# A change to a kernel

A Trainium2 kernel in raw Bass. Each change is traced through the code before it is run; then its result is given, and at the end why.

## The inputs

From the reference program:

~~~python
kernel_name = 'mk_prb_d1_jaxref_r4_2e98cc'
~~~

The reference program's inputs, by name, type and shape:

~~~text
L0_attn_x: float32 [4, 1024, 256]
L0_attn_Wq: float32 [256, 256]
L0_attn_bq: float32 [256]
L0_attn_Wk: float32 [256, 256]
L0_attn_bk: float32 [256]
L0_attn_Wv: float32 [256, 256]
L0_attn_bv: float32 [256]
L0_ffn_Wg: float32 [16, 256]
L0_ffn_We_gate: float32 [16, 128, 256]
L0_ffn_We_up: float32 [16, 128, 256]
L0_ffn_We_down: float32 [16, 256, 128]
L0_ffn_Ws_gate: float32 [512, 256]
L0_ffn_Ws_up: float32 [512, 256]
L0_ffn_Ws_down: float32 [256, 512]
L0_ffn_Wsg: float32 [1, 256]
~~~

## The kernel

This version passes the check below. Parts that the changes do not touch are left out, as marked.

~~~python
from contextlib import ExitStack
import numpy as np
import concourse.bass as bass
from concourse import mybir
F32 = mybir.dt.float32
F32R = mybir.dt.float32r
BF16 = mybir.dt.bfloat16
I32 = mybir.dt.int32
U32 = mybir.dt.uint32
ALU = mybir.AluOpType
ACT = mybir.ActivationFunctionType
X = mybir.AxisListType.X
P = 128
NB, NT, D = 4, 1024, 256
TILES = NB * NT // P
BT = NT // P
KD = D // P
NE, HID = 16, 128
SH = 512
SJ = SH // P
TOPK = 2
CT = 4
CHUNK = CT * P
NCH = TILES // CT
BLOCKS = TOPK * TILES + NE
PAIRS = BLOCKS // 2
RC = NE + 2
EPS = 1e-5
XR = 4
KEEP = 4
XF = 4
BANK = 512
HI, LO = 0, 1
PASSES = ((HI, HI), (HI, LO), (LO, HI))
def shape_constants():
    p = np.arange(P)
    col = np.arange(TILES * NE)
    j, e = p // NE, p % NE
    before = [(e[:, None] == col[None, :] % NE) & (P // NE * c + j[:, None] < col[None, :] // NE)
              for c in range(TILES * NE // P)]
    bf = np.concatenate([
        (p[:, None] < p[None, :]),
        np.ones((P, 2), bool),
        (e[:, None] == np.arange(NE)[None, :]),
        *before,
    ], axis=1).astype(np.float32)
    f = np.concatenate([
        np.eye(P, dtype=np.float32),
        np.tile(np.arange(NE, dtype=np.float32), (P, 1)),
        np.tile((np.arange(NE)[None, :] <= np.arange(NE)[:, None]).reshape(-1).astype(np.float32), (P, 1)),
        np.tile(np.arange(BLOCKS, dtype=np.float32), (P, 1)),
    ], axis=1)
    return f, bf
ORDER = [*range(6), *range(12, NE), *range(8, 12), 6, 7]
QT = TILES // 4
PER = P // NE
def plan():
    steps, held, unsplit, unscattered = [], [], list(range(NE)), list(range(KEEP))
    known = {"slots": False, "blocks": False}
    def hidden_held():
        while held:
            steps.append(("hidden", *held.pop(0)))
    def expert_next(c, j):
        if not unsplit:
            return
        expert = ORDER[unsplit[0]]
# ... lines 67 to 70 left out
        elif expert >= 12:
            now = known["blocks"]
        elif expert >= 8:
            now = c >= 6 and not unscattered
        else:
            now = c == NCH - 1 and j > 1
        if now:
            steps.append(("expert_split", unsplit.pop(0)))
    def up(c, j):
        steps.append(("gate_up", c, j))
        held.append((c, j))
        if j == 0 and KEEP <= c + 1 < NCH:
            steps.append(("tokens_normed", c + 1))
        if (c, j) == (0, 1):
            steps.append(("tokens_in", 1))
        if j >= 2 or (c, j) == (0, 1):
            hidden_held()
        if c > 0:
            expert_next(c, j)
    def down(c, m):
        steps.append(("down", c, m))
        if m == 1:
            if c + 2 < NCH:
                steps.append(("tokens_in", c + 2))
                if known["slots"]:
                    steps.append(("scatter", c + 2))
                    if unscattered:
                        steps.append(("scatter", unscattered.pop(0)))
            hidden_held()
    shared = []
    for c in range(NCH):
# ... lines 102 to 104 left out
        shared += [(up, c, j) for j in range(2, SJ)]
    def shared_next():
        part, c, n = shared.pop(0)
        part(c, n)
    def normed_root(*chunks):
        steps.append(("root", *chunks))
        steps.append(("invert", *chunks))
# ... lines 112 to 114 left out
    steps += [("pair_norm", 0), ("pair_norm", 1)]
    for g in range(TILES // 2 + 1):
        if g < TILES // 2:
            steps.append(("pair_turn", g))
        if g == 0:
            steps += [("expert_load", 0), ("expert_load", 1), ("zero_table",)]
        if g == 2:
            steps += [("tokens_in", 0), ("shared_weights", 2), ("shared_weights", 3)]
        if g == 3:
# ... lines 124 to 145 left out
    steps += [("ranks",), ("slot_sums",)]
    shared_next()
    steps.append(("slots",))
    steps += [("scatter", unscattered.pop(0)), ("scatter", unscattered.pop(0))]
    known["slots"] = True
    for _ in range(6):
        shared_next()
    steps += [("experts_of_blocks",), ("pair_scores",)]
    known["blocks"] = True
    while shared:
        shared_next()
    assert not unscattered and not unsplit
    steps += [("blk_load", b) for b in range(XR)]
    steps += [("blk_turn", 0), ("blk_turn", 1), ("down", NCH - 1, 0), ("down", NCH - 1, 1), ("qkv_load",)]
    beside = {5: ("qkv_split", 0), 6: ("qkv_split", 1), 9: ("qkv_split", 2), 12: ("batch_load", 0, 0),
# ... lines 161 to 176 left out
    def unit(b, u):
        return ("turns" if u < 2 else "values" if u in (4, 5) else "heads", b, u)
# ... lines 179 to 200 left out
class Places:
    def __init__(self, steps):
        self.nth, seen = {}, {}
        for step in steps:
            seen[step[0]] = self.nth[step] = seen.get(step[0], 0) + 1
        self.before, in_bank = {}, {}
        ring, turn, summed = 0, 0, False
        for step in steps:
# ... lines 209 to 213 left out
            elif kind == "tokens_in":
                banks = [(("turn", (turn + 1 + k) % 2), (*step, k)) for k in range(KD)]
                turn += KD
            elif kind == "blk_turn":
                banks = [(("turn", step[1] % 2), step)]
            elif kind == "first_turn":
                banks = [(("turn", step[2]), step)]
# ... lines 221 to 233 left out
    def turned(w):
        return w.T.reshape(-1, P, w.shape[0]).transpose(1, 0, 2)
# ... lines 236 to 245 left out
def build(nc, x, bq, bk, bv, Wqkv, Wr, We, Ws, const_f, const_b, out):
    steps = plan()
    places = Places(steps)
    nth, before = places.nth, places.before
    ctx = ExitStack()
    with ctx:
        top = [(nc.sbuf_base + 63) // 64 * 64]
        def region(nbytes):
            at = top[0]
            top[0] += (nbytes + 31) // 32 * 32
            assert top[0] <= nc.sbuf_usable_end, top[0]
            return at
        def at(name, off, shape, dt=F32):
            return nc.alloc_sbuf_tensor_at(name, shape, dt, offset=off)
        def own(name, shape, dt=F32):
            size = 4 if dt in (F32, F32R, I32, U32) else 2
            return at(name, region(size * int(np.prod(shape[1:]))), shape, dt)
        acc = own("acc", [P, TILES, D])
        EWC = 3 * D
        PART = 4 * KD * NT
# ... lines 266 to 277 left out
        stage_e = at("stage_e", r_st, [P, 2, EWC])
        def place_of(expert):
            return r_ew + expert * 2 * EWC * 4
        xTf = at("xTf", place_of(4), [P, XF, BANK])
        xn_r = at("xn_r", place_of(6), [P, XF, 2, D])
        xn_keep = at("xn_keep", place_of(8), [P, KEEP * CT, D])
# ... lines 284 to 288 left out
        blk_tmp = at("blk_tmp", place_of(14), [P, BLOCKS, NE])
        cb_before = at("cb_before", place_of(15), [P, TILES * NE // P, TILES * NE], BF16)
        slot_tmp = at("slot_tmp", place_of(15) + 4096, [P, TILES, NE])
        blk_x = at("blk_x", r_xn, [P, XR, 2, D])
        blk_xT = at("blk_xT", r_xt, [P, 2, 2, 2 * KD * P], F32R)
        blk_sil = at("blk_sil", r_h, [P, 2, 2, HID])
        blk_h = at("blk_h", r_h + 2048, [P, 2, 2, HID])
# ... lines 296 to 307 left out
        probs_f = at("probs_f", r_h, [P, 2, NT])
        v_f = at("v_f", r_h + 8192, [P, CT, D])
        rows_y = at("rows_y", r_xn, [P, 2, 2, D])
        cf = own("cf", [P, P + NE + NE * NE + BLOCKS])
        ident = cf[:, 0:P]
        iota_e = cf[:, P:P + NE]
        tri_e = cf[:, P + NE:P + NE + NE * NE]
        iota_b = cf[:, P + NE + NE * NE:P + NE + NE * NE + BLOCKS]
        cb = own("cb", [P, P + 2 + NE], BF16)
        earlier = cb[:, 0:P]
        ones = cb[:, P:P + 1]
        same_e = cb[:, P + 2:P + 2 + NE]
        CB = P + 2 + NE
# ... lines 321 to 333 left out
        score = own("score", [P, 3, TILES])
        slotf = own("slotf", [P, TOPK, TILES])
        slot = own("slot", [P, TOPK, TILES], U32)
        nblk_i = own("nblk_i", [P, 2, NE], I32)
        nblk = own("nblk", [P, 3, NE])
        blk_f = own("blk_f", [P, BLOCKS])
        blk_e = own("blk_e", [P, BLOCKS], I32)
# ... lines 341 to 345 left out
        rsum = own("rsum", [P, 2])
        stage_qkv = [at("stage_q", r_xr, [P, KD * D]), at("stage_k", r_xr + 4 * KD * D, [P, KD * D]),
                     at("stage_v", r_xn + 2 * D * 4 * XR, [P, KD * D])]
        zero = own("zero", [P, D])
        ps = ctx.enter_context(nc.psum_tensor("ps", [P, 8, BANK], F32))
        xtab = nc.dram_tensor("xtab", (BLOCKS * P, D), F32, kind="Internal").ap()
        ytab = nc.dram_tensor("ytab", (BLOCKS * P, D), F32, kind="Internal").ap()
        x_t = x.rearrange("(i p) d -> p i d", p=P)
        out_t = out.rearrange("(i p) d -> p i d", p=P)
        SCALE = float(D) ** -0.5
        def sem(name):
            return ctx.enter_context(nc.semaphore(name))
# ... lines 358 to 362 left out
        qkv_loaded = [sem(f"qkv_loaded{n}") for n in range(3)]
        xr_loaded = [sem("xr_loaded"), sem("xr_second_loaded")]
        blk_loaded = [sem(f"blk_loaded{n}") for n in range(XR)]
        zero_made, table_zeroed = sem("zero_made"), sem("table_zeroed")
        scattered = {name: [sem(f"scattered_{name}{n}") for n in range(CT)] for name in ("even", "odd", "kept")}
        y_stored = [sem(f"y_stored{n}") for n in range(XR)]
        gathered = [sem(f"gathered{n}") for n in range(2)]
        out_stored = sem("out_stored")
        stats, moments_made, var_made, root_made, inverted = (
            sem(n) for n in ("stats", "moments_made", "var_made", "root_made", "inverted"))
        pair_normed_v, pair_normed_a, tokens_normed = sem("pair_normed_v"), sem("pair_normed_a"), sem("tokens_normed")
        turned, xTf_copied, logits_made, logits_copied = (
            sem(n) for n in ("turned", "xTf_copied", "logits_made", "logits_copied"))
        tops, top_index, tanh_made, scored = sem("tops"), sem("top_index"), sem("tanh_made"), sem("scored")
        routed, routed_pe = sem("routed"), sem("routed_pe")
        shared_hi, shared_lo, expert_hi, expert_lo = (
            sem(n) for n in ("shared_hi", "shared_lo", "expert_hi", "expert_lo"))
        xT_hi, xT_lo = sem("xT_hi"), sem("xT_lo")
        gate, up, silu, hidden, hT_hi, hT_lo, downed, shared_added = (
            sem(n) for n in ("gate", "up", "silu", "hidden", "hT_hi", "hT_lo", "downed", "shared_added"))
        blk_turned, blk_xT_hi, blk_xT_lo, blk_gu, blk_silu, blk_hidden, blk_h_turned, blk_hT_hi, blk_hT_lo, blk_downed = (
            sem(n) for n in ("blk_turned", "blk_xT_hi", "blk_xT_lo", "blk_gu", "blk_silu", "blk_hidden", "blk_h_turned",
                             "blk_hT_hi", "blk_hT_lo", "blk_downed"))
# ... lines 386 to 393 left out
        TURNS = nth[("pair_turn", TILES // 2 - 1)] + KD * NCH
        ROUTED = {"ek": 2, "gap": 3, "hot": 6, "totals": 7, "summed": 14, "slots": 19, "blocks": 22}
        Y_LAST = 16 * (PAIRS // XR)
        KEPT_LAST = 16 * TOPK * KEEP
        turn_count, at_turn = 0, {}
        for step in steps:
            turn_count += {"pair_turn": 1, "tokens_in": KD}.get(step[0], 0)
            at_turn[step] = turn_count
        def inverse_of(c):
            return 5 * min(c, KEEP) + 4
        def xbT_turn(b, u, k):
            return (b * 2 + u) * KD + k + 1
        def spread_of(c):
            if c < KEEP:
                return scattered["kept"], KEPT_LAST
            return scattered["odd" if c % 2 else "even"], 16 * TOPK * ((c - KEEP) // 2 + 1)
        def pair_tile(g, n):
            return xn_keep[:, 2 * g + n, :] if 2 * g < KEEP * CT else xn_r[:, g % XF, n, :]
        def chunk_tile(c, n):
            if c < KEEP:
                return xn_keep[:, CT * c + n, :]
            return xn[:, n, :] if c % 2 == 0 else xn_r[:, n // 2, n % 2, :]
        def chunks_of(chunks):
            return slice(CT * chunks[0], CT * chunks[-1] + CT)
        def down_bank(c, m):
            return 6 + before[("down", c, m)][0]
        def sync_program(e):
            def load_x(c):
                e.dma_start(acc[:, CT * c:CT * c + CT, :], x_t[:, CT * c:CT * c + CT, :]).then_inc(x_loaded[c], 16)
            def load_shared(n):
                cols = slice(n * KD * SH, (n + 1) * KD * SH)
                e.dma_start(stage_s[:, cols], Ws[:, cols]).then_inc(shared_loaded[n], 16)
            def load_expert(n):
                e.dma_start(stage_e[:, n % 2, :], We[ORDER[n]]).then_inc(expert_loaded[n % 2], 16)
# ... lines 428 to 433 left out
            for c in range(4, NCH):
                load_x(c)
            e.dma_start(cf[:, P:], const_f[:, P:]).then_inc(const_f_loaded, 16)
            e.dma_start(cb[:, :], const_b[:, 0:CB]).then_inc(const_b_loaded, 16)
            e.dma_start(cb_before[:, :, :], const_b[:, CB:].rearrange("p (c n) -> p c n", n=TILES * NE)).then_inc(
                const_b_loaded, 16)
            for n, b in enumerate((bq, bk)):
                e.dma_start(bqk[:, n, :], b.rearrange("(k p) -> p k", p=P),
                            allow_slow_non_contiguous=True).then_inc(bias_loaded, 16)
            e.dma_start(bvb[:, :], bass.AP(tensor=bv.tensor, offset=bv.offset, ap=[[0, P], [1, D]])).then_inc(
                bias_loaded, 16)
            for kind, *a in steps:
                if kind == "expert_load":
                    load_expert(a[0])
                elif kind == "zero_table":
                    rows = BLOCKS * P // 4
                    e.wait_ge(zero_made, 1)
                    for n in range(4):
                        e.dma_start(xtab[n * rows:(n + 1) * rows, :].rearrange("(p r) d -> p r d", p=P),
                                    zero[:, :].unsqueeze(1).to_broadcast([P, rows // P, D])).then_inc(table_zeroed, 16)
                elif kind == "expert_split" and a[0] + 2 < NE:
                    e.wait_ge(expert_lo, a[0] + 1)
                    load_expert(a[0] + 2)
                elif kind == "blk_load":
                    b, q = a[0], a[0] % XR
                    if b == 0:
                        for c in (NCH - 2, NCH - 1, 0):
                            sems, value = spread_of(c)
                            for n in range(CT):
                                e.wait_ge(sems[n], value)
                        e.wait_ge(turned, TURNS)
                    if b == 2:
                        e.wait_ge(expert_lo, NE)
                    if b >= XR:
                        e.wait_ge(blk_turned, b - XR + 1)
                    e.dma_start(blk_x[:, q, :, :],
                                xtab[b * 2 * P:(b + 1) * 2 * P, :].rearrange("(n p) d -> p n d", p=P)).then_inc(
                        blk_loaded[q], 16)
                elif kind == "qkv_load":
                    e.wait_ge(downed, 4 * NCH)
                    for n in range(3):
                        e.dma_start(stage_qkv[n][:, :], Wqkv[:, n, :]).then_inc(qkv_loaded[n], 16)
                elif kind == "blk_down":
                    b, y = a[0], a[0] % XR
                    e.wait_ge(y_copied_a if b % 2 else y_copied_v, b // 2 + 1)
                    e.dma_start(ytab[b * 2 * P:(b + 1) * 2 * P, :].rearrange("(n p) d -> p n d", p=P),
                                blk_y[:, y, :, :]).then_inc(y_stored[y], 16)
# ... lines 481 to 493 left out
                elif kind == "finish":
                    i = a[0]
                    e.wait_ge(moe_added, TOPK * (i + 1))
                    e.dma_start(out_t[:, i, :], acc[:, i, :]).then_inc(out_stored, 16)
            e.wait_ge(out_stored, 16 * TILES)
        def pool_program(e):
            e.memset(zero[:, :], 0.0).then_inc(zero_made, 1)
            for kind, *a in steps:
                if kind == "scatter":
                    c = a[0]
                    sems, _ = spread_of(c)
                    if c == 0:
                        e.wait_ge(routed, ROUTED["slots"])
                        e.wait_ge(table_zeroed, 64)
                        e.wait_ge(pair_normed_v, KEEP * CT // 2)
                        e.wait_ge(pair_normed_a, KEEP * CT // 2)
                    if c >= KEEP:
                        e.wait_ge(tokens_normed, CT * (c - KEEP + 1))
                    for n in range(CT):
                        for k in range(TOPK):
                            e.indirect_dma_start(
                                out=xtab,
                                out_offset=bass.IndirectOffsetOnAxis(ap=slot[:, k, CT * c + n:CT * c + n + 1], axis=0),
                                in_=chunk_tile(c, n), in_offset=None, bounds_check=BLOCKS * P - 1,
                                oob_is_err=True).then_inc(sems[n], 16)
                elif kind == "gather":
                    i, r = a[0], a[0] % 2
                    if i == 0:
                        for s in y_stored:
                            e.wait_ge(s, Y_LAST)
                        e.wait_ge(blk_turned, PAIRS)
                    if i >= 2:
                        e.wait_ge(moe_added, TOPK * (i - 1))
                    for k in range(TOPK):
                        e.indirect_dma_start(
                            out=rows_y[:, r, k, :], out_offset=None, in_=ytab,
                            in_offset=bass.IndirectOffsetOnAxis(ap=slot[:, k, i:i + 1], axis=0),
                            bounds_check=BLOCKS * P - 1, oob_is_err=True).then_inc(gathered[r], 16)
        def tensor_program(e):
            def product(dst, stationary, moving, done, steps=KD):
                n, total = 0, steps * len(PASSES)
                for k in range(steps):
                    for p, q in PASSES:
                        ins = e.matmul(dst, stationary(p, k), moving(q, k), start=(n == 0), stop=(n == total - 1))
                        n += 1
                ins.then_inc(done, 1)
            def turn(dst, srcs, done):
                for n, s in enumerate(srcs):
                    ins = e.transpose(dst[:, n * P:(n + 1) * P], s, ident)
                ins.then_inc(done, 1)
            def turn_bank(who):
                bank, prev = before[who]
                if prev is None:
                    pass
                elif prev[0] == "pair_turn":
                    e.wait_ge(xTf_copied, nth[prev])
                elif prev[0] == "tokens_in":
                    e.wait_ge(xT_lo, KD * (nth[prev[:2]] - 1) + prev[2] + 1)
                elif prev[0] == "blk_turn":
                    e.wait_ge(blk_xT_lo, nth[prev])
                elif prev[0] == "first_turn":
                    e.wait_ge(xbT_lo, xbT_turn(0, *prev[1:]))
                return bank
            def ring_banks(who):
# ... lines 558 to 562 left out
                elif prev[0] == "turns":
                    e.wait_ge(xbT_lo, xbT_turn(*prev[1:], KD - 1))
                elif prev[0] == "heads":
                    e.wait_ge(head_lo, 2 * nth[prev])
# ... lines 567 to 571 left out
            def batch_turn(b, u, k, bank):
                t = xr[min(b, u)]
                turn(ps[:, bank, :], [t[:, n, k * P:(k + 1) * P] for n in range(CT)], xb_turned)
            expert_of = {}
            def weights(b, n, part, c0, width):
                return expert_w[:, bass.ds(expert_of[2 * b + n], 1), part, c0:c0 + width].rearrange("p a c -> p (a c)")
            for kind, *a in steps:
# ... lines 579 to 641 left out
                elif kind == "counts":
                    e.wait_ge(const_b_loaded, 32)
                    e.wait_ge(routed, ROUTED["hot"])
                    for n in range(TILES // PER):
                        ins = e.matmul(ps[:, 7, n:n + 1], hot[:, 2, n * PER:(n + 1) * PER, :], ones, start=True, stop=True)
                    ins.then_inc(routed_pe, 1)
                elif kind == "ranks":
                    e.wait_ge(shared_added, 2 * sum(1 for s in steps[:steps.index(("ranks",))] if s[0] == "down"))
                    e.matmul(ps[:, 6, :], earlier, hot[:, 2, :, :], start=True, stop=False)
                    e.wait_ge(routed, ROUTED["totals"])
                    for n in range(TILES // PER):
                        e.matmul(ps[:, 6, :], tot_b[:, n, :], cb_before[:, n, :], start=False,
                                 stop=(n == TILES // PER - 1))
                    for n in range(TILES // PER):
                        ins = e.matmul(ps[:, 7, 16:16 + NE], tot_b[:, n, :], same_e, start=(n == 0),
                                       stop=(n == TILES // PER - 1))
                    ins.then_inc(routed_pe, 1)
                elif kind == "blk_turn":
                    b, q = a[0], a[0] % XR
                    e.wait_ge(blk_loaded[q], 16 * (b // XR + 1))
                    bank = turn_bank(("blk_turn", b))
                    turn(ps[:, bank, :], [blk_x[:, q, n, k * P:(k + 1) * P] for n in range(2) for k in range(KD)],
                         blk_turned)
                elif kind == "blk_gate_up":
                    b, r = a[0], a[0] % 2
                    if b == 0:
                        e.wait_ge(routed, ROUTED["blocks"])
                        e.wait_ge(expert_lo, NE)
                        e.wait_ge(hidden, SJ * NCH)
                    if b % 2 == 0:
                        _, values = nc.values_load_multi_w_load_instructions(
# ... lines 673 to 772 left out
        def scalar_program(e):
            def copied(hi, src, done):
                e.activation(hi, src, ACT.Copy).then_inc(done, 1)
            e.dma_start(ident, const_f[:, 0:P]).then_inc(ident_loaded, 16)
            e.dma_start(router[:, :, :], Wr).then_inc(router_loaded, 16)
            e.wait_ge(zero_made, 1)
            e.activation(root_table[:, :], zero[:, 0:1], ACT.Sqrt)
            for kind, *a in steps:
                if kind == "root":
                    ts = chunks_of(a)
                    e.wait_ge(var_made, nth[("root", *a)])
                    e.activation(root_var[:, ts], var_q[:, ts], ACT.Sqrt).then_inc(root_made, 1)
                elif kind == "pair_norm":
                    g = a[0]
                    j = 2 * g + 1
                    e.wait_ge(inverted, inverse_of(j // CT) + 1)
                    if 2 * g >= KEEP * CT:
                        e.wait_ge(turned, at_turn[("pair_turn", g - XF)])
                    e.activation(pair_tile(g, 1), acc[:, j, :], ACT.Identity, bias=negm[:, j:j + 1],
                                 scale=rstd[:, j:j + 1]).then_inc(pair_normed_a, 1)
                elif kind == "pair_turn":
                    g = a[0]
                    e.wait_ge(turned, at_turn[("pair_turn", g)])
                    if g >= XF:
                        e.wait_ge(logits_made, g - XF + 1)
                    copied(xTf[:, g % XF, :], ps[:, before[("pair_turn", g)][0], :], xTf_copied)
                elif kind == "best_experts":
# ... lines 800 to 831 left out
                elif kind == "expert_split":
# ... lines 833 to 835 left out
                    if expert == 4:
                        e.wait_ge(logits_made, TILES // 2)
                        e.wait_ge(turned, at_turn[("pair_turn", TILES // 2 - 1)])
                    elif expert == 12:
                        e.wait_ge(routed, ROUTED["blocks"])
                        e.wait_ge(scored, 4)
                    elif expert == 13:
                        e.wait_ge(tanh_made, 5)
                    elif expert == 8:
                        for s in scattered["kept"]:
                            e.wait_ge(s, KEPT_LAST)
                    elif expert == 6:
                        e.wait_ge(turned, TURNS)
                        for s in scattered["odd"]:
                            e.wait_ge(s, spread_of(NCH - 1)[1])
                    copied(expert_w[:, expert, HI, :], stage_e[:, n % 2, :], expert_hi)
                elif kind == "pair_scores":
                    e.wait_ge(routed, ROUTED["gap"])
                    e.activation(score[:, 0, :], gap[:, :], ACT.Tanh, scale=0.5).then_inc(tanh_made, 1)
                elif kind == "blk_turn":
                    b, r = a[0], a[0] % 2
                    e.wait_ge(blk_turned, b + 1)
                    if b < 2:
                        e.wait_ge(up, SJ * NCH)
                    else:
                        e.wait_ge(blk_gu, 2 * (b - 1))
# ... lines 862 to 946 left out
        def vector_program(e):
            def remainder(lo, src, hi, done):
                e.tensor_tensor(lo, src, hi.bitcast(F32), ALU.subtract).then_inc(done, 1)
            def normed(dst, src, i, done):
                e.tensor_scalar(dst, src, moments[:, i, 0:1], rstd[:, i:i + 1], ALU.subtract, ALU.mult).then_inc(done, 1)
            for kind, *a in steps:
# ... lines 953 to 964 left out
                elif kind == "invert":
# ... lines 966 to 971 left out
                    e.wait_ge(inverted, 5 * n - 3)
                    e.tensor_tensor(std[:, ts], quotient[:, ts], root_var[:, ts], ALU.add).then_inc(inverted, 1)
                    e.wait_ge(inverted, 5 * n - 2)
                    e.reciprocal(rstd[:, ts], std[:, ts]).then_inc(inverted, 1)
                    e.wait_ge(inverted, 5 * n - 1)
                    e.scalar_tensor_tensor(out=negm[:, ts], in0=moments[:, ts, 0], scalar=-1.0, in1=rstd[:, ts],
                                           op0=ALU.mult, op1=ALU.mult).then_inc(inverted, 1)
                elif kind == "pair_norm":
                    g = a[0]
                    i = 2 * g
                    e.wait_ge(inverted, inverse_of(i // CT))
                    if i >= KEEP * CT:
                        e.wait_ge(turned, at_turn[("pair_turn", g - XF)])
                    normed(pair_tile(g, 0), acc[:, i, :], i, pair_normed_v)
                elif kind == "best_experts":
                    q = a[0]
                    qs = slice(q * QT, (q + 1) * QT)
# ... lines 989 to 997 left out
                    e.wait_ge(tanh_made, q + 1)
                    e.tensor_scalar(score[:, 2, qs], score[:, 2, qs], 0.5, 0.5, ALU.mult, ALU.add).then_inc(scored, 1)
                elif kind == "tokens_normed":
                    c = a[0]
                    for n in range(CT):
                        i = CT * c + n
                        if n == 0 and c == KEEP + 1:
                            e.wait_ge(turned, at_turn[("pair_turn", TILES // 2 - 1)])
                        elif n == 0 and c > KEEP + 1:
                            e.wait_ge(turned, at_turn[("tokens_in", c - 2)])
                        if c > KEEP + 1:
                            sems, value = spread_of(c - 2)
                            e.wait_ge(sems[n], value)
                        normed(chunk_tile(c, n), acc[:, i, :], i, tokens_normed)
                elif kind == "tokens_in":
                    c = a[0]
# ... lines 1014 to 1017 left out
                elif kind == "shared_weights":
                    n = a[0]
                    cols = slice(n * BANK, (n + 1) * BANK)
                    e.wait_ge(shared_hi, nth[("shared_weights", n)])
                    remainder(shared_w[:, LO, cols], stage_s[:, cols], shared_w[:, HI, cols], shared_lo)
                elif kind == "gate_up":
# ... lines 1024 to 1067 left out
                elif kind == "slot_sums":
# ... lines 1069 to 1084 left out
                    e.scalar_tensor_tensor(
                        out=slot_tmp[:, :, :], in0=nblk[:, 2, :].unsqueeze(1).to_broadcast([P, TILES, NE]),
                        scalar=float(P), in1=ps[:, 6, :].rearrange("p (t n) -> p t n", n=NE), op0=ALU.mult,
                        op1=ALU.add).then_inc(routed, 1)
                elif kind == "slots":
                    at = ROUTED["summed"]
                    blk2 = blk_tmp[:, 0:TILES, :]
                    for k in range(TOPK):
                        e.wait_ge(routed, at + 2 * k)
                        e.tensor_tensor(blk2, slot_tmp[:, :, :], hot[:, k, :, :], ALU.mult).then_inc(routed, 1)
                        e.wait_ge(routed, at + 2 * k + 1)
                        e.tensor_reduce(slotf[:, k, :], blk2, X, ALU.add).then_inc(routed, 1)
                    e.wait_ge(routed, at + 2 * TOPK)
                    e.tensor_copy(slot[:, :, :], slotf[:, :, :]).then_inc(routed, 1)
                elif kind == "experts_of_blocks":
                    at = ROUTED["slots"]
                    e.wait_ge(routed, at)
                    e.tensor_tensor(blk_tmp[:, :, :], nblk[:, 1, :].unsqueeze(1).to_broadcast([P, BLOCKS, NE]),
                                    iota_b.unsqueeze(2).to_broadcast([P, BLOCKS, NE]), ALU.is_le).then_inc(routed, 1)
                    e.wait_ge(routed, at + 1)
                    e.tensor_reduce(blk_f[:, :], blk_tmp[:, :, :], X, ALU.add).then_inc(routed, 1)
                    e.wait_ge(routed, at + 2)
                    e.tensor_scalar(blk_e[:, :], blk_f[:, :], float(NE - 1), None, ALU.min).then_inc(routed, 1)
                elif kind == "pair_scores":
                    e.wait_ge(tanh_made, 5)
                    e.tensor_scalar(score[:, 1, :], score[:, 0, :], -0.5, 0.5, ALU.mult, ALU.add).then_inc(scored, 1)
                    e.wait_ge(scored, 5)
                    e.tensor_scalar(score[:, 0, :], score[:, 0, :], 0.5, 0.5, ALU.mult, ALU.add).then_inc(scored, 1)
                elif kind == "blk_turn":
                    b, r = a[0], a[0] % 2
# ... lines 1115 to 1229 left out
def kernel(**inputs):
# ... lines 1231 to 1237 left out
    cf, cb = shape_constants()
# ... lines 1239 to 1243 left out
    for name, a in given.items():
        arrays[f"in_{name}"] = a
        args.append(nc.dram_tensor(f"in_{name}", a.shape, mybir.dt.from_np(a.dtype), kind="ExternalInput").ap())
    args.append(nc.dram_tensor("out_0", (NB * NT, D), F32, kind="ExternalOutput").ap())
# ... lines 1248 to 1251 left out
~~~

## The check

Each version is built for the chip and then run in the instruction-level simulator with its race detector on. The run must end, and the outputs must be finite and agree with the reference within bounds. A version can fail by a data race, a semaphore race, a deadlock, NaN or inf, wrong values, a read of memory that it has not written, or a refusal by the build. The simulator fills memory that was never written with NaN and refuses most reads of bytes that still belong to an earlier tile.

## Change 1, to the kernel above

~~~diff
--- before.py
+++ after.py
@@ -5,6 +5,7 @@
 F32 = mybir.dt.float32
 F32R = mybir.dt.float32r
 BF16 = mybir.dt.bfloat16
+F16 = mybir.dt.float16
 I32 = mybir.dt.int32
 U32 = mybir.dt.uint32
 ALU = mybir.AluOpType
@@ -30,6 +31,9 @@
 KEEP = 4
 XF = 4
 BANK = 512
+MAPPED = 4
+MAPS = TILES // MAPPED
+MIDDLE = TILES * P // 2
 HI, LO = 0, 1
 PASSES = ((HI, HI), (HI, LO), (LO, HI))
 def shape_constants():
@@ -48,14 +52,15 @@
         np.eye(P, dtype=np.float32),
         np.tile(np.arange(NE, dtype=np.float32), (P, 1)),
         np.tile((np.arange(NE)[None, :] <= np.arange(NE)[:, None]).reshape(-1).astype(np.float32), (P, 1)),
-        np.tile(np.arange(BLOCKS, dtype=np.float32), (P, 1)),
+        np.tile(np.arange(P, dtype=np.float32), (P, 1)),
+        (P * np.arange(TILES)[None, :] + p[:, None] - MIDDLE).astype(np.float32),
     ], axis=1)
     return f, bf
 ORDER = [*range(6), *range(12, NE), *range(8, 12), 6, 7]
 QT = TILES // 4
 PER = P // NE
 def plan():
-    steps, held, unsplit, unscattered = [], [], list(range(NE)), list(range(KEEP))
+    steps, held, unsplit, unmapped = [], [], list(range(NE)), list(range(MAPS))
     known = {"slots": False, "blocks": False}
     def hidden_held():
         while held:
@@ -71,7 +76,7 @@
         elif expert >= 12:
             now = known["blocks"]
         elif expert >= 8:
-            now = c >= 6 and not unscattered
+            now = c >= 6 and not unmapped
         else:
             now = c == NCH - 1 and j > 1
         if now:
@@ -92,10 +97,6 @@
         if m == 1:
             if c + 2 < NCH:
                 steps.append(("tokens_in", c + 2))
-                if known["slots"]:
-                    steps.append(("scatter", c + 2))
-                    if unscattered:
-                        steps.append(("scatter", unscattered.pop(0)))
             hidden_held()
     shared = []
     for c in range(NCH):
@@ -115,9 +116,9 @@
     steps += [("pair_norm", 0), ("pair_norm", 1)]
     for g in range(TILES // 2 + 1):
         if g < TILES // 2:
-            steps.append(("pair_turn", g))
+            steps += [("pair_turn", g), ("rows_store", g)]
         if g == 0:
-            steps += [("expert_load", 0), ("expert_load", 1), ("zero_table",)]
+            steps += [("expert_load", 0), ("expert_load", 1)]
         if g == 2:
             steps += [("tokens_in", 0), ("shared_weights", 2), ("shared_weights", 3)]
         if g == 3:
@@ -146,15 +147,23 @@
     steps += [("ranks",), ("slot_sums",)]
     shared_next()
     steps.append(("slots",))
-    steps += [("scatter", unscattered.pop(0)), ("scatter", unscattered.pop(0))]
+    steps.append(("slot_parts",))
     known["slots"] = True
-    for _ in range(6):
+    for n in range(6):
         shared_next()
+        if n % 2:
+            steps.append(("rows_map", unmapped.pop(0)))
     steps += [("experts_of_blocks",), ("pair_scores",)]
     known["blocks"] = True
     while shared:
-        shared_next()
-    assert not unscattered and not unsplit
+        for _ in range(2):
+            if shared:
+                shared_next()
+        if unmapped:
+            steps.append(("rows_map", unmapped.pop(0)))
+            if not unmapped:
+                steps.append(("rows_known",))
+    assert not unmapped and not unsplit
     steps += [("blk_load", b) for b in range(XR)]
     steps += [("blk_turn", 0), ("blk_turn", 1), ("down", NCH - 1, 0), ("down", NCH - 1, 1), ("qkv_load",)]
     beside = {5: ("qkv_split", 0), 6: ("qkv_split", 1), 9: ("qkv_split", 2), 12: ("batch_load", 0, 0),
@@ -214,6 +223,9 @@
             elif kind == "tokens_in":
                 banks = [(("turn", (turn + 1 + k) % 2), (*step, k)) for k in range(KD)]
                 turn += KD
+            elif kind == "rows_map":
+                turn += 1
+                banks = [(("turn", turn % 2), step)]
             elif kind == "blk_turn":
                 banks = [(("turn", step[1] % 2), step)]
             elif kind == "first_turn":
@@ -289,6 +301,7 @@
         blk_tmp = at("blk_tmp", place_of(14), [P, BLOCKS, NE])
         cb_before = at("cb_before", place_of(15), [P, TILES * NE // P, TILES * NE], BF16)
         slot_tmp = at("slot_tmp", place_of(15) + 4096, [P, TILES, NE])
+        slot_hot = at("slot_hot", place_of(8) + 4 * KEEP * CT * D, [P, 2 * MAPPED, TOPK, P + BLOCKS], F16)
         blk_x = at("blk_x", r_xn, [P, XR, 2, D])
         blk_xT = at("blk_xT", r_xt, [P, 2, 2, 2 * KD * P], F32R)
         blk_sil = at("blk_sil", r_h, [P, 2, 2, HID])
@@ -308,11 +321,13 @@
         probs_f = at("probs_f", r_h, [P, 2, NT])
         v_f = at("v_f", r_h + 8192, [P, CT, D])
         rows_y = at("rows_y", r_xn, [P, 2, 2, D])
-        cf = own("cf", [P, P + NE + NE * NE + BLOCKS])
+        cf = own("cf", [P, P + NE + NE * NE + P + TILES])
         ident = cf[:, 0:P]
         iota_e = cf[:, P:P + NE]
         tri_e = cf[:, P + NE:P + NE + NE * NE]
-        iota_b = cf[:, P + NE + NE * NE:P + NE + NE * NE + BLOCKS]
+        iota_p = cf[:, P + NE + NE * NE:P + NE + NE * NE + P]
+        iota_b = iota_p[:, 0:BLOCKS]
+        token = cf[:, P + NE + NE * NE + P:P + NE + NE * NE + P + TILES]
         cb = own("cb", [P, P + 2 + NE], BF16)
         earlier = cb[:, 0:P]
         ones = cb[:, P:P + 1]
@@ -334,6 +349,10 @@
         score = own("score", [P, 3, TILES])
         slotf = own("slotf", [P, TOPK, TILES])
         slot = own("slot", [P, TOPK, TILES], U32)
+        slot_i = own("slot_i", [P, 2, TOPK, TILES], I32)
+        slot_part = own("slot_part", [P, 2, TOPK, TILES])
+        row_f = own("row_f", [P, BLOCKS])
+        row = own("row", [P, BLOCKS], U32)
         nblk_i = own("nblk_i", [P, 2, NE], I32)
         nblk = own("nblk", [P, 3, NE])
         blk_f = own("blk_f", [P, BLOCKS])
@@ -346,9 +365,10 @@
         rsum = own("rsum", [P, 2])
         stage_qkv = [at("stage_q", r_xr, [P, KD * D]), at("stage_k", r_xr + 4 * KD * D, [P, KD * D]),
                      at("stage_v", r_xn + 2 * D * 4 * XR, [P, KD * D])]
-        zero = own("zero", [P, D])
+        zero = own("zero", [P, 1])
         ps = ctx.enter_context(nc.psum_tensor("ps", [P, 8, BANK], F32))
-        xtab = nc.dram_tensor("xtab", (BLOCKS * P, D), F32, kind="Internal").ap()
+        rows = nc.dram_tensor("rows", (TILES * P, D), F32, kind="Internal").ap()
+        rows_t = rows.rearrange("(i p) d -> p i d", p=P)
         ytab = nc.dram_tensor("ytab", (BLOCKS * P, D), F32, kind="Internal").ap()
         x_t = x.rearrange("(i p) d -> p i d", p=P)
         out_t = out.rearrange("(i p) d -> p i d", p=P)
@@ -363,8 +383,8 @@
         qkv_loaded = [sem(f"qkv_loaded{n}") for n in range(3)]
         xr_loaded = [sem("xr_loaded"), sem("xr_second_loaded")]
         blk_loaded = [sem(f"blk_loaded{n}") for n in range(XR)]
-        zero_made, table_zeroed = sem("zero_made"), sem("table_zeroed")
-        scattered = {name: [sem(f"scattered_{name}{n}") for n in range(CT)] for name in ("even", "odd", "kept")}
+        zero_made = sem("zero_made")
+        rows_stored = [sem(f"rows_stored{n}") for n in range(XF)]
         y_stored = [sem(f"y_stored{n}") for n in range(XR)]
         gathered = [sem(f"gathered{n}") for n in range(2)]
         out_stored = sem("out_stored")
@@ -375,6 +395,8 @@
             sem(n) for n in ("turned", "xTf_copied", "logits_made", "logits_copied"))
         tops, top_index, tanh_made, scored = sem("tops"), sem("top_index"), sem("tanh_made"), sem("scored")
         routed, routed_pe = sem("routed"), sem("routed_pe")
+        slot_parted, slot_hot_made, rows_mapped, rows_summed = (
+            sem(n) for n in ("slot_parted", "slot_hot_made", "rows_mapped", "rows_summed"))
         shared_hi, shared_lo, expert_hi, expert_lo = (
             sem(n) for n in ("shared_hi", "shared_lo", "expert_hi", "expert_lo"))
         xT_hi, xT_lo = sem("xT_hi"), sem("xT_lo")
@@ -394,7 +416,7 @@
         TURNS = nth[("pair_turn", TILES // 2 - 1)] + KD * NCH
         ROUTED = {"ek": 2, "gap": 3, "hot": 6, "totals": 7, "summed": 14, "slots": 19, "blocks": 22}
         Y_LAST = 16 * (PAIRS // XR)
-        KEPT_LAST = 16 * TOPK * KEEP
+        ROWS_LAST = 16 * (TILES // 2 // XF)
         turn_count, at_turn = 0, {}
         for step in steps:
             turn_count += {"pair_turn": 1, "tokens_in": KD}.get(step[0], 0)
@@ -403,10 +425,6 @@
             return 5 * min(c, KEEP) + 4
         def xbT_turn(b, u, k):
             return (b * 2 + u) * KD + k + 1
-        def spread_of(c):
-            if c < KEEP:
-                return scattered["kept"], KEPT_LAST
-            return scattered["odd" if c % 2 else "even"], 16 * TOPK * ((c - KEEP) // 2 + 1)
         def pair_tile(g, n):
             return xn_keep[:, 2 * g + n, :] if 2 * g < KEEP * CT else xn_r[:, g % XF, n, :]
         def chunk_tile(c, n):
@@ -445,32 +463,18 @@
             for kind, *a in steps:
                 if kind == "expert_load":
                     load_expert(a[0])
-                elif kind == "zero_table":
-                    rows = BLOCKS * P // 4
-                    e.wait_ge(zero_made, 1)
-                    for n in range(4):
-                        e.dma_start(xtab[n * rows:(n + 1) * rows, :].rearrange("(p r) d -> p r d", p=P),
-                                    zero[:, :].unsqueeze(1).to_broadcast([P, rows // P, D])).then_inc(table_zeroed, 16)
+                elif kind == "rows_store":
+                    g = a[0]
+                    e.wait_ge(pair_normed_v, g + 1)
+                    e.wait_ge(pair_normed_a, g + 1)
+                    pair = xn_keep[:, 2 * g:2 * g + 2, :] if 2 * g < KEEP * CT else xn_r[:, g % XF, :, :]
+                    e.dma_start(rows_t[:, 2 * g:2 * g + 2, :], pair).then_inc(rows_stored[g % XF], 16)
                 elif kind == "expert_split" and a[0] + 2 < NE:
                     e.wait_ge(expert_lo, a[0] + 1)
                     load_expert(a[0] + 2)
-                elif kind == "blk_load":
-                    b, q = a[0], a[0] % XR
-                    if b == 0:
-                        for c in (NCH - 2, NCH - 1, 0):
-                            sems, value = spread_of(c)
-                            for n in range(CT):
-                                e.wait_ge(sems[n], value)
-                        e.wait_ge(turned, TURNS)
-                    if b == 2:
-                        e.wait_ge(expert_lo, NE)
-                    if b >= XR:
-                        e.wait_ge(blk_turned, b - XR + 1)
-                    e.dma_start(blk_x[:, q, :, :],
-                                xtab[b * 2 * P:(b + 1) * 2 * P, :].rearrange("(n p) d -> p n d", p=P)).then_inc(
-                        blk_loaded[q], 16)
                 elif kind == "qkv_load":
                     e.wait_ge(downed, 4 * NCH)
+                    e.wait_ge(expert_lo, NE)
                     for n in range(3):
                         e.dma_start(stage_qkv[n][:, :], Wqkv[:, n, :]).then_inc(qkv_loaded[n], 16)
                 elif kind == "blk_down":
@@ -499,23 +503,37 @@
         def pool_program(e):
             e.memset(zero[:, :], 0.0).then_inc(zero_made, 1)
             for kind, *a in steps:
-                if kind == "scatter":
-                    c = a[0]
-                    sems, _ = spread_of(c)
-                    if c == 0:
-                        e.wait_ge(routed, ROUTED["slots"])
-                        e.wait_ge(table_zeroed, 64)
-                        e.wait_ge(pair_normed_v, KEEP * CT // 2)
-                        e.wait_ge(pair_normed_a, KEEP * CT // 2)
-                    if c >= KEEP:
-                        e.wait_ge(tokens_normed, CT * (c - KEEP + 1))
-                    for n in range(CT):
+                if kind == "rows_map":
+                    g = a[0]
+                    if g == 0:
+                        e.wait_ge(slot_parted, 4)
+                        e.wait_ge(turned, at_turn[("tokens_in", KEEP - 1)])
+                    for n in range(MAPPED):
+                        i = MAPPED * g + n
+                        if g >= 2:
+                            e.wait_ge(rows_mapped, i - 2 * MAPPED + 1)
+                        hot_of = slot_hot[:, i % (2 * MAPPED), :, :]
                         for k in range(TOPK):
-                            e.indirect_dma_start(
-                                out=xtab,
-                                out_offset=bass.IndirectOffsetOnAxis(ap=slot[:, k, CT * c + n:CT * c + n + 1], axis=0),
-                                in_=chunk_tile(c, n), in_offset=None, bounds_check=BLOCKS * P - 1,
-                                oob_is_err=True).then_inc(sems[n], 16)
+                            e.tensor_scalar(hot_of[:, k, 0:P], iota_p, slot_part[:, 1, k, i:i + 1], None,
+                                            ALU.is_equal).then_inc(slot_hot_made, 1)
+                            e.tensor_scalar(hot_of[:, k, P:P + BLOCKS], iota_b, slot_part[:, 0, k, i:i + 1],
+                                            token[:, i:i + 1], ALU.is_equal, ALU.mult).then_inc(slot_hot_made, 1)
+                elif kind == "blk_load":
+                    b, q = a[0], a[0] % XR
+                    if b == 0:
+                        e.wait_ge(rows_summed, MAPS + 1)
+                        for s in rows_stored:
+                            e.wait_ge(s, ROWS_LAST)
+                        e.wait_ge(turned, TURNS)
+                    if b == 2:
+                        e.wait_ge(expert_lo, NE)
+                    if b >= XR:
+                        e.wait_ge(blk_turned, b - XR + 1)
+                    for n in range(2):
+                        e.indirect_dma_start(
+                            out=blk_x[:, q, n, :], out_offset=None, in_=rows,
+                            in_offset=bass.IndirectOffsetOnAxis(ap=row[:, 2 * b + n:2 * b + n + 1], axis=0),
+                            bounds_check=TILES * P - 1, oob_is_err=True).then_inc(blk_loaded[q], 16)
                 elif kind == "gather":
                     i, r = a[0], a[0] % 2
                     if i == 0:
@@ -549,6 +567,8 @@
                     e.wait_ge(xTf_copied, nth[prev])
                 elif prev[0] == "tokens_in":
                     e.wait_ge(xT_lo, KD * (nth[prev[:2]] - 1) + prev[2] + 1)
+                elif prev[0] == "rows_map":
+                    e.wait_ge(rows_summed, nth[prev])
                 elif prev[0] == "blk_turn":
                     e.wait_ge(blk_xT_lo, nth[prev])
                 elif prev[0] == "first_turn":
@@ -656,9 +676,20 @@
                         ins = e.matmul(ps[:, 7, 16:16 + NE], tot_b[:, n, :], same_e, start=(n == 0),
                                        stop=(n == TILES // PER - 1))
                     ins.then_inc(routed_pe, 1)
+                elif kind == "rows_map":
+                    g = a[0]
+                    bank = turn_bank(("rows_map", g))
+                    for n in range(MAPPED):
+                        i = MAPPED * g + n
+                        e.wait_ge(slot_hot_made, 2 * TOPK * (i + 1))
+                        hot_of = slot_hot[:, i % (2 * MAPPED), :, :]
+                        for k in range(TOPK):
+                            ins = e.matmul(ps[:, bank, 0:BLOCKS], hot_of[:, k, 0:P], hot_of[:, k, P:P + BLOCKS],
+                                           start=(n + k == 0), stop=(n + k == MAPPED + TOPK - 2))
+                        ins.then_inc(rows_mapped, 1)
                 elif kind == "blk_turn":
                     b, q = a[0], a[0] % XR
-                    e.wait_ge(blk_loaded[q], 16 * (b // XR + 1))
+                    e.wait_ge(blk_loaded[q], 16 * 2 * (b // XR + 1))
                     bank = turn_bank(("blk_turn", b))
                     turn(ps[:, bank, :], [blk_x[:, q, n, k * P:(k + 1) * P] for n in range(2) for k in range(KD)],
                          blk_turned)
@@ -788,6 +819,8 @@
                     e.wait_ge(inverted, inverse_of(j // CT) + 1)
                     if 2 * g >= KEEP * CT:
                         e.wait_ge(turned, at_turn[("pair_turn", g - XF)])
+                    if g >= KEEP * CT // 2 + XF:
+                        e.wait_ge(rows_stored[g % XF], 16 * (g // XF))
                     e.activation(pair_tile(g, 1), acc[:, j, :], ACT.Identity, bias=negm[:, j:j + 1],
                                  scale=rstd[:, j:j + 1]).then_inc(pair_normed_a, 1)
                 elif kind == "pair_turn":
@@ -842,12 +875,13 @@
                     elif expert == 13:
                         e.wait_ge(tanh_made, 5)
                     elif expert == 8:
-                        for s in scattered["kept"]:
-                            e.wait_ge(s, KEPT_LAST)
+                        e.wait_ge(turned, at_turn[("tokens_in", KEEP - 1)])
+                        for s in rows_stored:
+                            e.wait_ge(s, ROWS_LAST)
+                    elif expert == 10:
+                        e.wait_ge(rows_mapped, TILES)
                     elif expert == 6:
                         e.wait_ge(turned, TURNS)
-                        for s in scattered["odd"]:
-                            e.wait_ge(s, spread_of(NCH - 1)[1])
                     copied(expert_w[:, expert, HI, :], stage_e[:, n % 2, :], expert_hi)
                 elif kind == "pair_scores":
                     e.wait_ge(routed, ROUTED["gap"])
@@ -982,6 +1016,8 @@
                     e.wait_ge(inverted, inverse_of(i // CT))
                     if i >= KEEP * CT:
                         e.wait_ge(turned, at_turn[("pair_turn", g - XF)])
+                    if g >= KEEP * CT // 2 + XF:
+                        e.wait_ge(rows_stored[g % XF], 16 * (g // XF))
                     normed(pair_tile(g, 0), acc[:, i, :], i, pair_normed_v)
                 elif kind == "best_experts":
                     q = a[0]
@@ -1003,11 +1039,10 @@
                         i = CT * c + n
                         if n == 0 and c == KEEP + 1:
                             e.wait_ge(turned, at_turn[("pair_turn", TILES // 2 - 1)])
+                            for s in rows_stored:
+                                e.wait_ge(s, ROWS_LAST)
                         elif n == 0 and c > KEEP + 1:
                             e.wait_ge(turned, at_turn[("tokens_in", c - 2)])
-                        if c > KEEP + 1:
-                            sems, value = spread_of(c - 2)
-                            e.wait_ge(sems[n], value)
                         normed(chunk_tile(c, n), acc[:, i, :], i, tokens_normed)
                 elif kind == "tokens_in":
                     c = a[0]
@@ -1096,6 +1131,29 @@
                         e.tensor_reduce(slotf[:, k, :], blk2, X, ALU.add).then_inc(routed, 1)
                     e.wait_ge(routed, at + 2 * TOPK)
                     e.tensor_copy(slot[:, :, :], slotf[:, :, :]).then_inc(routed, 1)
+                elif kind == "slot_parts":
+                    e.wait_ge(routed, ROUTED["slots"] - 1)
+                    e.tensor_copy(slot_i[:, 0, :, :], slotf[:, :, :]).then_inc(slot_parted, 1)
+                    e.wait_ge(slot_parted, 1)
+                    e.tensor_scalar(slot_i[:, 1, :, :], slot_i[:, 0, :, :], P.bit_length() - 1, None,
+                                    ALU.logical_shift_right).then_inc(slot_parted, 1)
+                    e.wait_ge(slot_parted, 2)
+                    e.tensor_copy(slot_part[:, 0, :, :], slot_i[:, 1, :, :]).then_inc(slot_parted, 1)
+                    e.wait_ge(slot_parted, 3)
+                    e.scalar_tensor_tensor(out=slot_part[:, 1, :, :], in0=slot_part[:, 0, :, :], scalar=-float(P),
+                                           in1=slotf[:, :, :], op0=ALU.mult, op1=ALU.add).then_inc(slot_parted, 1)
+                elif kind == "rows_map":
+                    g = a[0]
+                    found = ps[:, before[("rows_map", g)][0], 0:BLOCKS]
+                    e.wait_ge(rows_mapped, MAPPED * (g + 1))
+                    if g == 0:
+                        e.tensor_scalar(row_f[:, :], found, float(MIDDLE), None, ALU.add).then_inc(rows_summed, 1)
+                    else:
+                        e.wait_ge(rows_summed, g)
+                        e.tensor_tensor(row_f[:, :], row_f[:, :], found, ALU.add).then_inc(rows_summed, 1)
+                elif kind == "rows_known":
+                    e.wait_ge(rows_summed, MAPS)
+                    e.tensor_copy(row[:, :], row_f[:, :]).then_inc(rows_summed, 1)
                 elif kind == "experts_of_blocks":
                     at = ROUTED["slots"]
                     e.wait_ge(routed, at)
~~~

### Trace

1. The hunks in order.
 - Constants: F16; MAPPED=4, MAPS=8, MIDDLE=2048. In `const_f`, the BLOCKS iota becomes a P-wide iota plus a token table.
 - `plan`: scatters and `zero_table` go. `rows_store`, `slot_parts`, `rows_map`, `rows_known` come.
 - `Places`: `rows_map` takes a turn bank.
 - SBUF: `slot_hot`, wider `cf`, `slot_i`, `slot_part`, `row_f`, `row`; `zero` shrinks. DRAM: `rows` replaces `xtab`.
 - Semaphores: `rows_stored`, `slot_parted`, `slot_hot_made`, `rows_mapped`, `rows_summed` replace the scatter ones.
 - Sync: stores rows and loses `blk_load`. `qkv_load` gains `expert_lo`.
 - Pool: one-hot builds and indirect `blk_load`.
 - PE: map matmuls, the `turn_bank` case, the new `blk_loaded` count.
 - ACT and Vector: waits in `pair_norm`, `expert_split`, `tokens_normed`; Vector bodies for parts, map and known.

2. Arithmetic of the map. Slots reach at most 80*128-1=10239. `P.bit_length() - 1` is 7, and the shift runs int32 to int32. By the Trainium skill's raw-bit mode (DVE scalar operands page), such shifts are exact. Part 0 is the block; part 1 is `slotf - 128*block`, from 0 to 127. The matmul yields out[pos, block] = token. Tokens run from -2048 (i=0, p=0) to 2047 (i=31, p=127), and every one of those integers is exact in fp16. PSUM sums in fp32. MIDDLE is added once, at g=0, so `row` is 0..4095. An unused slot gives 2048, a written, in-bounds row; its result goes to a `ytab` row that no gather names. Values hold.

3. Flags. `start=(n + k == 0)` is true only at n=0,k=0. `stop=(n + k == 4)` is true only at n=3,k=1. Each `rows_mapped` increment sits on the k=1 matmul. Both operands are fp16, output is P x 80 fp32 in one bank.

4. `slot_parts` waits for `routed` 18. `summed` is 14 and the two multiply/reduce pairs reach 18, so `slotf` is complete. The four ops chain through `slot_parted` 1, 2, 3 and end at 4. Pool waits for 4 before its first read.

5. Who gives Pool `iota_p` and `token`? `cf[:, P:]` is one DMA, widened with the tile: 128+16+256+128+32 columns on both sides. Vector has used `iota_e`/`tri_e` for routing before `slot_parted`, so its wait carries over. That wait is in left-out lines.

6. Ring of `slot_hot`, eight tiles. i=0..7 have no slot wait. i=8 (g=2) waits `rows_mapped` 1, i=15 waits 8, i=31 waits 24: each is tile i-8's last matmul. PE waits `slot_hot_made` 4*(i+1): 4, then 68 at i=16, 128 at i=31; Pool makes four per tile. Consecutive Pool ops do not read each other's output, so the skew between Q7 cores described in the Trainium skill's GPSIMD page has nothing stale to find here.

7. Bytes of `slot_hot`. It starts at place 8 + 16384 and takes 8*2*208*2=6656, ending at 23040. Expert stride is 6144, so it covers parts of experts 10 and 11; expert 12 begins at 24576. ACT's order is 12..15, 8, 9, 10, 11, and expert 10 waits `rows_mapped` 32. `xn_keep` ends exactly where `slot_hot` begins. Lines 284 to 288 may place another name there; they are not shown.

8. Does Pool's wait for `turned` at `tokens_in` 3 close a cycle? The old plan had to scatter chunks 4..7 from `down(c,1)` with slots known, once each, and chunk 3 through `unscattered`. So `slots` falls after `down(1,1)`, which emits `tokens_in` 3. That turn precedes `rows_map` 0 on PE. No cycle.

9. Does the plan end? Six shared parts follow `slots`, with three maps; five maps need ten more. If the chunk list has the usual six parts, `slots` comes after 14 to 19 of 46 parts, so mapping ends near part 30 to 35, about the start of chunk 6. Experts 8..11 then have the ups of chunk 6 and j=0,1 of chunk 7, six at most and about five at worst; 6 and 7 take j=2,3. The assertion holds under that reading; lines 102 to 104 are left out.

10. Turn banks. `tokens_in` uses (turn+1)%2 then (turn+2)%2 and adds 2; `rows_map` adds 1 and uses turn%2, the same continuation. A successor waits `rows_summed` nth[prev], which is g+1 and is raised by Vector's PSUM read. Vector reads after `rows_mapped` 4(g+1). No two engines meet in the bank. The consumer bodies of `tokens_in` are left out; the printed `pair_turn` copy takes its bank from `before`. `rows_map` does not increment `turned`, and `turn_count` does not count it.

11. `rows_stored`. Pair g uses semaphore g%4. `pair_norm` 12 rewrites `xn_r[0]` and waits 16*3=48: stores 0, 4, 8. Store 12 cannot be in flight, since it waits for both norms of 12. Pair 15 waits 48 on semaphore 3: 3, 7, 11. g=8..11 are the first uses of `xn_r`. ROWS_LAST is 64, four stores each. Full totals only, so the shared-semaphore hazard of the Trainium skill's DMA page is avoided.

12. Can Sync's ordered `rows_store` stall the norms for ever? `rows_store` g follows `pair_turn` g and needs norm g, already needed by that turn. Norm 12 already waited for turn 8, next to store 8. The order remains acyclic.

13. Removed waits. `tokens_normed` 5 rewrites `xn_r` after all `rows_stored`; 6 and 7 need only the transposes of 4 and 5, since no DMA reads those tiles now. Expert 8 overwrites `xn_keep` after turn of `tokens_in` 3 and all stores. Expert 6 follows on the same engine and has TURNS.

14. The scatter's `routed` 19 wait also ordered Pool's later gather reads of `slot`. Is it lost? Pool now waits `rows_summed` 9. Vector's `experts_of_blocks` step does `e.wait_ge(routed, at)` with at=19 and stands before `rows_known`, so the 9 is raised after the slot copy has completed. That order survives.

15. `blk_load` on Pool. b=0 waits `rows_summed` 9 (eight sums plus the copy), all row stores, and TURNS for the bytes of `xn`. Two DMAs add 32; PE waits 32 at b=0..3, 64 at b=4, 320 at b=39. Pair b+4 waits `blk_turned` b+1, after PE saw the full count. The form equals the working gather, with bounds 4095.

16. Sync lost the transitive waits of `blk_load`. `qkv_load` gets `expert_lo` NE back and keeps `downed` 32, which follows all turns on PE. `batch_load` sits in lines 481 to 493, left out.

17. `zero` is one column: the printed ACT read is `zero[:, 0:1]`, after `zero_made`. Private SBUF grows by 512+512+320+320+320-992=992 bytes; the total cannot be formed. Vector's map add has one PSUM input.

18. Weighing: no printed line fails. The riskiest new access is Pool's indirect read of `rows` into `blk_x`; at b=0 it is closed by `e.wait_ge(rows_summed, MAPS + 1)`, the `ROWS_LAST` waits and `e.wait_ge(turned, TURNS)`. Remaining risk is in unseen Sync lines and unseen placements. The forecast is that the check should pass.

Verdict before the run: it passes the check (chance of passing: 83 in 100).

### Result

The version passed the check.

## Why change 1 passed

A near version failed with a data race:

~~~text
RaceCondition: Single-core race (core 0)
WRITE(stage_v_121) without proper synchronization with prior op READ(stage_e_56) which is DVE instruction #365, but this WRITE is only synchronized with DVE instructions through #364. The current op is SDMA packets on HWDGE queue of SP (qSPDynamicHW) engines 0,1,2,3,4,5,6,7,8,9,10,11,12,13,14,15 (#51 on engine 0).
Prior Instruction I-2868 : DVE TensorTensor wait:S[expert_hi]>=16 out=[dt.float32r@expert_w_50_set+11520:[[24576, 128], [1, 768]]] in=[dt.float32@stage_e_56_set+768:[[1536, 128], [1, 768]], dt.float32@expert_w_50_set+10752:[[24576, 128], [1, 768]]] op=AluOpType.subtract  update:S[expert_lo]++1
[cut]
~~~

From that version to this one:

~~~diff
--- before.py
+++ after.py
@@ -475,4 +475,5 @@
                 elif kind == "qkv_load":
                     e.wait_ge(downed, 4 * NCH)
+                    e.wait_ge(expert_lo, NE)
                     for n in range(3):
                         e.dma_start(stage_qkv[n][:, :], Wqkv[:, n, :]).then_inc(qkv_loaded[n], 16)
~~~

The place likeliest to break is `qkv_load` on Sync. Before the change, Sync itself ran `blk_load`, whose `if b == 2: e.wait_ge(expert_lo, NE)` stood ahead of `qkv_load` in the plan, so it covered the weight loads too. The change moves `blk_load` to Pool, and a wait there does not hold Sync. The line `e.wait_ge(expert_lo, NE)` in `qkv_load` puts it back.

The near version differs only by lacking that line. Its message names the pair: the SP DMA write of `stage_v` against the Vector subtract that reads `stage_e`, waits for `expert_hi` 16 and increments `expert_lo`. That is the last expert's remainder, in `stage_e[:, 1, :]`. The write was synchronized only through DVE instruction #364; the read is #365. So `e.wait_ge(downed, 4 * NCH)` (32) does not cover this read.

The deciding rule comes from the message and the code: a DMA write over a staging buffer must be ordered after the last read by another engine, by a wait on the issuing engine. The Trainium skill's DMA page says semaphore waits happen on the issuing sequencer, before dispatch. The fault of the near version on a chip is not run.

The trace in hindsight. Step 16 decided it: Sync lost the waits of `blk_load`, and "`qkv_load` gets `expert_lo` NE back". It did not name the bytes; the message supplies them, `stage_v` over `stage_e`. The recounts hold: `rows_stored` 48 and 64, `rows_mapped` 24, `slot_hot` 6656 bytes, `blk_loaded` 320, growth 992 bytes.

Step 9 rested on left-out `plan` lines, step 5 on unseen Vector waits, step 7 on unseen placements, step 10 on unseen `tokens_in` bodies, step 16 on unseen `batch_load` lines. The pass settles, for the simulator, that the plan's assertion holds, that space suffices and that no race was reported there.

To carry over. When DMA issues move from one queue to another, list every wait that left the old queue and check which later DMAs on that queue read or overwrite bytes those waits protected against accesses by another engine; each must still be covered by a wait that stands ahead of it there.
